# A change to a kernel

A Trainium2 kernel in raw Bass. Each change is traced through the code before it is run; then its result is given, and at the end why.

## The inputs

From the reference program:

~~~python
kernel_name = 'mk_macaron_d1_jaxref_r8_d07b52'
~~~

The reference program's inputs, by name, type and shape:

~~~text
L0_attn_x: float32 [4, 1024, 128]
L0_attn_w_qkv: float32 [128, 384]
L0_attn_w_proj: float32 [128, 128]
L0_ffn_router_w: float32 [128, 14]
L0_ffn_rms_w: float32 [14, 128]
L0_ffn_w1: float32 [14, 128, 256]
L0_ffn_w2: float32 [14, 256, 128]
L0_ffn_rms_w_s: float32 [2, 128]
L0_ffn_w1_s: float32 [2, 128, 256]
L0_ffn_w2_s: float32 [2, 256, 128]
~~~

## The kernel

This version passes the check below. Parts that the changes do not touch are left out, as marked.

~~~python
import math
from contextlib import ExitStack
import concourse.bass as bass
import numpy as np
from concourse import mybir
from concourse.alu_op_type import AluOpType as ALU
F32 = mybir.dt.float32
BF16 = mybir.dt.bfloat16
U32 = mybir.dt.uint32
I32 = mybir.dt.int32
ACT = mybir.ActivationFunctionType
AXX = mybir.AxisListType.X
P = 128
BATCH, SEQ, D = 4, 1024, 128
HEADS, DH = 16, 8
HID = 256
E_ROUTED, E_SHARED = 14, 2
EXPERTS = E_ROUTED + E_SHARED
LN_EPS, RMS_EPS, GATE_EPS = 1e-5, 1.1920929e-07, 1e-9
TILES = BATCH * SEQ // P
BT = SEQ // P
CT = 4
CHUNK = CT * P
CHUNKS = TILES // CT
HALVES = [(e, half) for e in range(E_ROUTED, EXPERTS) for half in range(2)]
NH = len(HALVES)
SHARED = NH * CHUNKS // 2
RING = 4
GROUPS = 2
GT = TILES // GROUPS
GC = CHUNKS // GROUPS
TOP_K = 2
RTILES = (TOP_K * GT * P + E_ROUTED * (P - 1)) // P
PAIRS = (RTILES + 1) // 2
RTILES = 2 * PAIRS
RS = 16
UNROLL = 4
LOOPS = (5, 2)
ROUTED = GROUPS * PAIRS
LATE = SHARED + ROUTED
BLOCK = 4
BLOCKS = GT // BLOCK
GH = 4
UNITS = HEADS // GH
PARTS = 3
TERMS = PARTS * PARTS * DH
PASS1_ROWS = TERMS + PARTS
PASS2_ROWS = PASS1_ROWS + PARTS
HALF = 512
VW = DH + 1
MASKED = -1e30
STEPS = [(jt, max(HALF * ih, P * jt), HALF * (ih + 1) - max(HALF * ih, P * jt), ih)
         for ih in range(2) for jt in range(4 * (ih + 1))]
NS = len(STEPS)
LAST_OF_HALF = {0: 3, 1: NS - 1}
def first_pass_banks():
    banks = []
    for it in range(BT):
        if it >= 4:
            banks += [([(h, it, 0, HALF)], 0) for h in range(GH)]
        width = P * (it % 4 + 1)
        each = {1: 4, 2: 2, 3: 1, 4: 1}[it % 4 + 1]
        for h0 in range(0, GH, each):
            banks.append(([(h, it, HALF * (it // 4), width) for h in range(h0, h0 + each)], it // 4))
    return banks
BANKS = first_pass_banks()
NB = len(BANKS)
BANKS_IN = [3, 3, 3, 3, 4, 4, 3, 3, 2, 3, 4, 3]
AHEAD = 8
EARLY = sum(BANKS_IN[AHEAD:])
assert sum(BANKS_IN) == NB
def banks_at(s):
    if s < AHEAD:
        first = EARLY + sum(BANKS_IN[:s])
        return range(first, first + BANKS_IN[s]), 1
    first = sum(BANKS_IN[AHEAD:s])
    return range(first, first + BANKS_IN[s]), 2
TURN = 6
FIRST_STEPS = [(0, 0, s) for s in range(TURN)]
BODY_STEPS = ([(0, 0, s) for s in range(TURN, NS)] + [(0, g, s) for g in range(1, UNITS) for s in range(NS)]
              + [(1, 0, s) for s in range(TURN)])
LAST_STEPS = BODY_STEPS[:-TURN]
def uses_at(g, s):
# ... lines 84 to 94 left out
    if g == 2 and s == 0:
        at.append("v1")
    return at
NEXT_BATCHS = ("xn0", "xn1", "q0", "q1", "k0", "k1", "v0", "v1")
START = [(0, 0, 0, n) for n in (*NEXT_BATCHS, "max")]
USES = [(db, g, s, n) for db, g, s in BODY_STEPS for n in uses_at(g, s)]
USES_LAST = [(db, g, s, n) for db, g, s in LAST_STEPS for n in uses_at(g, s)
             if n not in NEXT_BATCHS and (g, s, n) != (UNITS - 1, 8, "max")]
END = [(1, 0, 1, "o1"), (1, 0, 2, "att0"), (1, 0, 3, "att1"), (1, 0, 4, "proj0"), (1, 0, 5, "proj1")]
def numbered(uses, g, s, db=0):
    return [(i, n) for i, (d, ug, us, n) in enumerate(uses) if (d, ug, us) == (db, g, s)]
CHOOSE_AT = [1, 2, 3, 4, 5]
PLACE_AT = [8, 9, 10, 11, 12]
EXPS_AT = 4
RANKS_CHUNK = [4, 4]
RANKS_AT = 6
ADD_AT = [8, 9, 12, 13, 15, 16, 18, 19]
STATS_PAIRS = [17, 18]
NORMED_AT = 20
PROLOGUE_PAIRS = [21, 22]
STEPS_ADD_AT = [0, 0, 1, 1, 2, 3, 4, 5]
PROLOGUE_LATE = len(NEXT_BATCHS) - len(PROLOGUE_PAIRS)
LATE_ADD_AT = [8, 9, 12, 13, 15]
Q_PARTS_FROM, K_PARTS_FROM = 1, 5
POOLS_BATCH = 2
POOLS_CHUNKS = range(POOLS_BATCH * BT // CT, (POOLS_BATCH + 1) * BT // CT)
STATS_AT = [7, 8, 9, 10]
NORM_TILES = BT // len(STATS_AT)
NORMED_IN = [3, 3, 2]
def build(nc, x, x_rows, w_qkv, w_proj, router_w, rms_w, w1, w2, rms_w_s, w1_s, w2_s, alibi, out):
    ctx = ExitStack()
    with ctx:
        def sb(name, shape, dt=F32):
            return ctx.enter_context(nc.sbuf_tensor(name, shape, dt))
        def sem(name):
            return ctx.enter_context(nc.semaphore(name))
        xs = sb("xs", [P, TILES, D])
        w12 = sb("w12", [P, EXPERTS, 2 * HID])
        w1s = w12[:, :, 0:HID]
        w2s = w12[:, :, HID:2 * HID].rearrange("p e (c d) -> p e c d", d=D)
        wr = sb("wr", [P, E_ROUTED])
        rms_rows = sb("rms_rows", [EXPERTS, D])
        rms_cols = sb("rms_cols", [P, EXPERTS])
        wqkv = sb("wqkv", [P, 3 * D])
        wproj = sb("wproj", [P, D])
        ident = sb("ident", [P, P])
        identb = sb("identb", [P, P], BF16)
        maskb = sb("maskb", [P, P], BF16)
        experts_row = sb("experts_row", [P, E_ROUTED])
        minus_half = sb("minus_half", [P, GT])
        ln_eps = sb("ln_eps", [P, GT])
        one = sb("one", [P, 1])
        stats = sb("stats", [P, GT, 6])
        mv = sb("mv", [P, TILES, 2])
        var_eps = sb("var_eps", [P, GT])
        rstd = sb("rstd", [P, GT])
        ms = sb("ms", [P, GT])
        rr = sb("rr", [P, TILES])
        inv_rms = sb("inv_rms", [P, TILES])
        xT2 = [sb(f"xT{i}", [P, CHUNK]) for i in range(2)]
        work = sb("work", [P, 2 * RING, CHUNK])
        th = [work[:, i, :] for i in range(RING)]
        uu = [work[:, RING + i, :] for i in range(RING)]
        mx8 = sb("mx8", [P, GT, 8])
# ... lines 159 to 183 left out
        def table(*dims, rows=P):
            at = taken[0]
            taken[0] += int(np.prod(dims))
            assert taken[0] <= 4 * SEQ
            flat = region_a[0:rows, :, :].rearrange("p a n -> p (a n)")[:, at:taken[0]]
            if len(dims) == 2:
                return flat.rearrange("p (a b) -> p a b", b=dims[1])
            return flat.rearrange("p (a b c) -> p a b c", b=dims[1], c=dims[2])
        lg = table(GT, E_ROUTED)
        below = table(GT, E_ROUTED + 1)
# ... lines 194 to 209 left out
        def xh_tile(t):
            return xh[:, (t + GT) % TILES, :]
# ... lines 212 to 224 left out
        ks = [sb(f"ks{g}", [PASS2_ROWS, GH, SEQ], BF16) for g in range(UNITS - 1)] + [late_rows[:, 1]]
        ONES_FROM = 64
# ... lines 227 to 236 left out
        sorted_x = [nc.dram_tensor(f"sorted_x{i}", [RTILES * P, D], F32, kind="Internal").ap()
                    for i in range(GROUPS)]
        sorted_y = [nc.dram_tensor(f"sorted_y{i}", [RTILES * P, D], F32, kind="Internal").ap()
                    for i in range(GROUPS)]
        q_scr = nc.dram_tensor("q_scr", [5, DH, HEADS, SEQ], BF16, kind="Internal").ap()
        k_scr = nc.dram_tensor("k_scr", [PARTS, DH, HEADS, SEQ], BF16, kind="Internal").ap()
        a_scr = nc.dram_tensor("a_scr", [PARTS, HEADS, SEQ], BF16, kind="Internal").ap()
        m_scr = nc.dram_tensor("m_scr", [2, PARTS, GH, BT, P], BF16, kind="Internal").ap()
        banks = ctx.enter_context(nc.psum_tensor("banks", [P, 8, 512], F32))
# ... lines 246 to 252 left out
        ps_1 = [banks[:, 4 + i, :] for i in range(2)]
# ... lines 254 to 313 left out
        s_b1 = sem("a_first_pass_bank")
        s_red = sem("a_first_pass_reduced")
# ... lines 316 to 324 left out
        def _(sp):
            def load_batch(b):
                sp.dma_start(xs[:, b * BT:(b + 1) * BT, :], x[:, b * BT:(b + 1) * BT, :]).then_inc(s_x[b], 16)
            for b in range(GT // BT):
                load_batch(b)
            for dst, src in ((wr[:, :], router_w),
                             (rms_rows[0:E_ROUTED, :], rms_w), (rms_rows[E_ROUTED:EXPERTS, :], rms_w_s),
                             (w1s[:, E_ROUTED:EXPERTS, :], w1_s.rearrange("e d f -> d e f")),
                             *[(w2s[:, E_ROUTED:EXPERTS, c, :], w2_s[:, c * P:(c + 1) * P, :].rearrange(
                                 "e p d -> p e d")) for c in range(2)]):
                sp.dma_start(dst, src).then_inc(s_wsh, 16)
            for b in range(GT // BT, BATCH):
                load_batch(b)
            def fill(i):
                for at in range(0, RTILES, TILES):
                    n = min(TILES, RTILES - at)
                    sp.dma_start(sorted_x[i][at * P:(at + n) * P, :], x_rows[0:n * P, :]).then_inc(s_fill[i], 16)
            fill(0)
            for dst, src in ((w1s[:, 0:E_ROUTED, :], w1.rearrange("e d f -> d e f")),
                             *[(w2s[:, 0:E_ROUTED, c, :], w2[:, c * P:(c + 1) * P, :].rearrange(
                                 "e p d -> p e d")) for c in range(2)]):
                sp.dma_start(dst, src).then_inc(s_wrt, 16)
            fill(1)
            for dst, src in ((wqkv[:, :], w_qkv), (wproj[:, :], w_proj)):
                sp.dma_start(dst, src).then_inc(s_wat, 16)
            sp.dma_start(al[0:HEADS, :], alibi).then_inc(s_al, 16)
            def write_bias():
                sp.wait_ge(s_alp, 1)
                sp.dma_start(a_scr.rearrange("c h n -> h c n"), ap[0:HEADS, :, :]).then_inc(s_alw, 16)
                sp.wait_ge(s_alw, 16)
                sp.wait_ge(s_ones, 1)
                for g in range(UNITS - 1):
                    bias_rows(g)
            def bias_rows(g):
                sp.dma_start(ks[g][TERMS:PASS1_ROWS, :, :],
                             a_scr[:, g * GH:(g + 1) * GH, :]).then_inc(s_alr, 16)
            def write_parts(b):
                sp.wait_ge(s_parts, 2 * b + 1)
                for c in range(5):
                    sp.dma_start(q_scr[c].rearrange("d h n -> h d n"), qp[:, c % PARTS, :]).then_inc(s_pw, 16)
                sp.wait_ge(s_parts, 2 * b + 2)
                for c in range(PARTS):
                    sp.dma_start(k_scr[c].rearrange("d h n -> h d n"), kp[:, c, :]).then_inc(s_pw, 16)
                sp.wait_ge(s_pw, 128 * b + 128)
            def load_rows(g):
                for a in range(PARTS):
                    rows = slice(a * PARTS * DH, (a + 1) * PARTS * DH)
                    for dst, src in ((qs[g], q_scr[a:a + PARTS]), (ks[g], k_scr)):
                        sp.dma_start(dst[rows, :, :], src[:, :, g * GH:(g + 1) * GH, :].rearrange(
                            "c d h n -> (c d) h n")).then_inc(s_rows[g], 16)
            def max_rows(b, g):
                u = b * UNITS + g
                sp.wait_ge(s_mp, u + 1)
                sp.dma_start(m_scr[g % 2].rearrange("c h t p -> (h t) c p"), mp[:, :, :]).then_inc(s_mw, 16)
                sp.wait_ge(s_mw, 16 * u + 16)
                sp.dma_start(qs[g][PASS1_ROWS:PASS2_ROWS, :, :],
                             m_scr[g % 2].rearrange("c h t p -> c h (t p)")).then_inc(s_mrow, 16)
            def rows_of(b, g, before):
                sp.wait_ge(s_pv, 2 + (before * UNITS + g + 1) * NS)
                load_rows(g)
            def pairs(f):
                o = ffn[f]
                def load(r, i, k):
                    q0 = r * PAIRS + k
                    if k >= 2 or r:
                        sp.wait_ge(o.pt, UNROLL * i + q0 - 1)
                    rows = sorted_x[r].rearrange("(j t p) d -> j p t d", p=P, t=2)
                    sp.dma_start(xld[q0 % 2][:, :, :], rows[bass.ds(UNROLL * i + k, 1)].rearrange(
                        "j p t d -> (j p) t d")).then_inc(o.xl[q0 % 2], 16)
                for r in range(GROUPS):
                    sp.wait_ge(o.sc[r], 16 * TOP_K * GT)
                    load(r, 0, 0)
                    load(r, 0, 1)
                    with sp.Fori(0, LOOPS[r]) as i:
                        for k in range(UNROLL):
                            load(r, i, k + 2)
# ... lines 401 to 407 left out
            max_rows(0, 0)
            sp.wait_ge(ffn[0].add, GROUPS * BLOCKS)
            for rows in (qs[UNITS - 1][TERMS:PASS1_ROWS], ks[UNITS - 1][PASS1_ROWS:PASS2_ROWS]):
                sp.dma_start(rows, ks[0][PASS1_ROWS:PASS2_ROWS, :, :]).then_inc(s_alr, 16)
            bias_rows(UNITS - 1)
            load_rows(UNITS - 1)
            with sp.Fori(0, BATCH - 1) as b:
                max_rows(b, 1)
                max_rows(b, 2)
# ... lines 417 to 423 left out
            for g in range(1, UNITS):
                max_rows(BATCH - 1, g)
            pairs(1)
            for t in range(0, TILES, BLOCK):
                sp.wait_ge(ffn[1].add, t // BLOCK + 1)
                sp.dma_start(out[:, t:t + BLOCK, :], xs[:, t:t + BLOCK, :]).then_inc(s_out, 16)
            sp.wait_ge(s_out, 16 * (TILES // BLOCK))
        @block.gpsimd
        def _(pool):
            nc.gpsimd.memset(ident[:, :], 0.0)
            pool.drain()
            nc.gpsimd.affine_select(out=ident[:, :], in_=ident[:, :], compare_op=ALU.not_equal, fill=1.0,
                                    base=0, pattern=[[-1, P]], channel_multiplier=1)
            pool.drain().then_inc(s_id, 1)
            nc.gpsimd.memset(identb[:, :], 0.0)
            nc.gpsimd.memset(maskb[:, :], 0.0)
            nc.gpsimd.memset(minus_half[:, :], -0.5)
            nc.gpsimd.memset(ln_eps[:, :], LN_EPS)
            nc.gpsimd.memset(one[:, :], 1.0)
            nc.gpsimd.memset(tri[:, :], 1.0)
            nc.gpsimd.memset(onesb[:, :], 1.0)
            nc.gpsimd.memset(ones_e[:, :], 1.0)
            nc.gpsimd.memset(go_on[:, :, :], 1.0)
            nc.gpsimd.iota(experts_row[:, :], pattern=[[1, E_ROUTED]], base=0, channel_multiplier=0,
                           allow_small_or_imprecise_dtypes=True)
            nc.gpsimd.iota(hundreds[:, :], pattern=[[P, GT]], base=0, channel_multiplier=0,
                           allow_small_or_imprecise_dtypes=True)
            nc.gpsimd.iota(tiles_row[:, :], pattern=[[1, RTILES]], base=0, channel_multiplier=0,
                           allow_small_or_imprecise_dtypes=True)
            pool.drain()
            nc.gpsimd.affine_select(out=identb[:, :], in_=identb[:, :], compare_op=ALU.not_equal, fill=1.0,
                                    base=0, pattern=[[-1, P]], channel_multiplier=1)
            nc.gpsimd.affine_select(out=tri[:, :], in_=tri[:, :], compare_op=ALU.is_gt, fill=0.0,
                                    base=0, pattern=[[1, P]], channel_multiplier=-1)
            nc.gpsimd.memset(go_on[:, :, 0:1], 0.0)
            nc.gpsimd.affine_select(out=maskb[:, :], in_=maskb[:, :], compare_op=ALU.is_ge, fill=MASKED,
                                    base=0, pattern=[[-1, P]], channel_multiplier=1)
            pool.drain().then_inc(s_c, 1)
            def powers(t0, n, rms):
                v = slice(t0, t0 + n)
                w = slice(0, n)
                nc.gpsimd.tensor_tensor(var_eps[:, w], mv[:, v, 1], ln_eps[:, w], ALU.add)
                pool.drain()
                nc.gpsimd.tensor_tensor(rstd[:, w], var_eps[:, w], minus_half[:, w], ALU.pow)
                pool.drain()
                if not rms:
                    return
                nc.gpsimd.tensor_tensor(ms[:, w], mv[:, v, 1], rstd[:, w], ALU.mult)
                pool.drain()
                nc.gpsimd.tensor_tensor(ms[:, w], ms[:, w], rstd[:, w], ALU.mult)
                pool.drain()
                nc.gpsimd.tensor_scalar(ms[:, w], ms[:, w], RMS_EPS, None, ALU.add)
                pool.drain()
                nc.gpsimd.tensor_tensor(rr[:, v], ms[:, w], minus_half[:, w], ALU.pow)
                pool.drain()
                nc.gpsimd.tensor_tensor(inv_rms[:, v], ms[:, w], rr[:, v], ALU.mult)
                pool.drain()
                nc.gpsimd.tensor_tensor(rr[:, v], rr[:, v], rstd[:, w], ALU.mult)
                pool.drain()
            def ffn_norms(f):
                o = ffn[f]
                for b in range(BATCH):
                    pool.wait_ge(o.mv, b + 1)
                    powers(b * BT, BT, True)
                    if b != POOLS_BATCH:
                        pool.drain().then_inc(o.rr, 1)
                        continue
                    if f:
                        pool.wait_ge(s_free, 1 + len(START) + (BATCH - 1) * len(USES) + len(USES_LAST) + len(END))
                    for c in range(b * BT // CT, (b + 1) * BT // CT):
                        for t in range(c * CT, (c + 1) * CT):
# ... lines 495 to 497 left out
            def scatter(f, r):
                o = ffn[f]
                pool.wait_ge(o.pos, r + 1)
                pool.wait_ge(s_fill[r], 16 * -(-RTILES // TILES))
                for t in range(GT):
                    for k in range(TOP_K):
                        nc.gpsimd.indirect_dma_start(
                            out=sorted_x[r], out_offset=bass.IndirectOffsetOnAxis(ap=pos[r][:, k, t:t + 1], axis=0),
                            in_=xh_tile(r * GT + t), in_offset=None).then_inc(o.sc[r], 16)
            def gather(f, r):
                o = ffn[f]
                for i in range(2):
                    pool.wait_ge(o.ys[i], 16 + 16 * sum(q % 2 == i for q in range((r + 1) * PAIRS)))
                for t in range(GT):
                    for k in range(TOP_K):
                        nc.gpsimd.indirect_dma_start(
                            out=got[r][:, k, t, :], out_offset=None, in_=sorted_y[r],
                            in_offset=bass.IndirectOffsetOnAxis(ap=pos[r][:, k, t:t + 1], axis=0),
                            ).then_inc(o.got[r][t // BLOCK], 16)
            def split(src, parts, tmp, n):
                nc.gpsimd.tensor_tensor(parts[:n, 0, :], src[:n, :], one[:n, :].to_broadcast([n, SEQ]), ALU.mult)
                pool.drain()
                nc.gpsimd.tensor_tensor(tmp[:n, :], src[:n, :], parts[:n, 0, :], ALU.subtract)
                pool.drain()
                nc.gpsimd.tensor_copy(parts[:n, 1, :], tmp[:n, :])
                pool.drain()
                nc.gpsimd.tensor_tensor(parts[:n, 2, :], tmp[:n, :], parts[:n, 1, :], ALU.subtract)
            def values(b):
                v = vst[:, :, :].rearrange("p t (h d) -> p t h d", d=DH)
                for jt in range(BT):
                    if not isinstance(b, int):
                        pool.wait_ge(s_pv, 2 + b * UNITS * NS - (BT - 1 - jt))
                    nc.gpsimd.tensor_tensor(vaug[:, jt, :, 0:DH], v[:, jt, :, :],
                                            one[:, :].unsqueeze(2).to_broadcast([P, HEADS, DH]),
                                            ALU.mult).then_inc(s_va, 1)
            def norm(b):
                pool.wait_ge(s_mv, b + 1)
                powers(0, BT, False)
                pool.drain().then_inc(s_rr, 1)
            def make_parts(b, base, names):
                at = {n: i for i, (_, _, _, n) in enumerate(names)}
                pool.wait_ge(s_free, base + at["q1"] + 2)
                pool.wait_ge(s_pw, 128 * b)
                split(qf, qp, rest, P)
                pool.drain().then_inc(s_parts, 1)
                pool.wait_ge(s_free, base + at["k1"] + 2)
                split(kf, kp, rest, P)
                pool.drain().then_inc(s_parts, 1)
            def ones(g):
                pool.drain()
                nc.gpsimd.memset(ks[g][ONES_FROM:PASS2_ROWS, :, :], 1.0)
                nc.gpsimd.memset(qs[g][ONES_FROM:PASS2_ROWS, :, :], 1.0)
# ... lines 550 to 561 left out
            norm(0)
            pool.wait_ge(s_free, 1 + len(START) - 1)
            values(0)
            gather(0, 1)
            with pool.Fori(0, BATCH - 1) as b:
                norm(b + 1)
                make_parts(b + 1, len(START) + b * len(USES), USES)
                pool.wait_ge(s_free, 2 + len(START) + b * len(USES) + [u[3] for u in USES].index("v1"))
                values(b + 1)
            ffn_norms(1)
# ... lines 572 to 576 left out
        def _(act):
            def transposed(f, i):
                o = ffn[f]
                act.wait_ge(o.xt, i + 1)
                if i < CHUNKS:
                    nc.scalar.activation(xT[i], ps_t[i % 2], ACT.Copy).then_inc(o.xts, 1)
                else:
                    act.wait_ge(o.h, LATE + NH * (i - CHUNKS - 1) if i >= CHUNKS + 2 else SHARED)
                    nc.scalar.activation(xT[i % 2], ps_t[0], ACT.Copy).then_inc(o.xts, 1)
            def exps(f, r):
                act.wait_ge(ffn[f].lgs, r + 1)
                nc.scalar.activation(ex[:, :, :], below[:, :, :], ACT.Exp).then_inc(ffn[f].ex, 1)
            def run_ffn(f, prologue=False):
                o = ffn[f]
                def tanh(n):
                    act.wait_ge(o.h, n + 1)
                    nc.scalar.activation(th[n % RING], ps_h[n % RING], ACT.Tanh, scale=0.5).then_inc(o.t, 1)
                for c in range(GC, CHUNKS):
                    if c == RANKS_CHUNK[f]:
# ... lines 596 to 601 left out
                def bring(r, i, k):
                    q0 = r * PAIRS + k
                    act.wait_ge(o.pt, UNROLL * i + q0 + 1)
                    act.wait_ge(o.h, SHARED + UNROLL * i + q0 - 1)
                    nc.scalar.activation(xTp[q0 % 2][:, :], ps_tp[q0 % 2][:, 0:2 * P],
                                         ACT.Copy).then_inc(o.pe, 1)
                def pair_tanh(r, i, k):
                    q0 = r * PAIRS + k
                    act.wait_ge(o.h, SHARED + UNROLL * i + q0 + 1)
                    nc.scalar.activation(th[q0 % 2], ps_h[q0 % 2], ACT.Tanh, scale=0.5).then_inc(o.t, 1)
                def out_rows(r, i, k):
                    q0 = r * PAIRS + k
                    act.wait_ge(o.used, RING + SHARED + UNROLL * i + q0 + 1)
                    act.wait_ge(o.ys[q0 % 2], 16 * (UNROLL // 2 * i + q0 // 2 + 1))
                    nc.scalar.activation(ysb[q0 % 2].rearrange("p t d -> p (t d)"),
                                         ps_y[q0 % 2][:, 0:2 * D], ACT.Copy).then_inc(o.ye, 1)
                def store(r, i, k):
                    q0 = r * PAIRS + k
                    act.wait_ge(o.ye, 2 + UNROLL * i + q0 + 1)
                    rows = sorted_y[r].rearrange("(j t p) d -> j p t d", p=P, t=2)
                    act.dma_start(rows[bass.ds(UNROLL * i + k, 1)].rearrange("j p t d -> (j p) t d"),
                                  ysb[q0 % 2][:, :, :]).then_inc(o.ys[q0 % 2], 16)
# ... lines 624 to 645 left out
                for m in range(SHARED):
# ... lines 647 to 649 left out
                    if prologue and m < PROLOGUE_LATE:
                        i = len(PROLOGUE_PAIRS) + m
                        use(None, 0, i, START[i][3])
            def use(b, base, i, name):
                if name[:-1] not in ("xn", "q", "k", "v", "att"):
                    return
                j = int(name[-1])
                cols = slice(j * 512, (j + 1) * 512)
                act.wait_ge(s_use, base + i + 1)
                if name[:-1] == "q" and b is not None:
                    act.wait_ge(s_parts, 2 * b + 2)
# ... lines 661 to 674 left out
            def output(u, ih):
                act.wait_ge(s_pv, 2 + u * NS + LAST_OF_HALF[ih] + 1)
                nc.scalar.activation(oT[ih][:, :], ps_o, ACT.Copy).then_inc(s_ot, 1)
            def steps(b0, span, uses):
                base = len(START) + b0 * len(USES)
                before = []
                for db, g, s in span:
                    b = b0 + db
                    u = b * UNITS + g
                    jt, i0, w, ih = STEPS[s]
                    for pair in range(2):
                        n = u * 2 * NS + 2 * s + pair
                        act.wait_ge(s_s, n + 1)
                        if pair == 0:
                            act.wait_ge(s_pv, u * NS + s + 1)
                        nc.scalar.activation(pT[s % 2][pair][:, :, 0:w], ps_s[pair][:, :, 0:w],
                                             ACT.Exp).then_inc(s_e, 1)
                        if pair == 1:
                            if s == LAST_OF_HALF[0] + 1:
                                output(u, 0)
                            if s == 0 and (g or not isinstance(b, int) or b):
                                output(u - 1, 1)
                        if pair == 0:
                            for i, name in before:
                                use(b0, base, i, name)
                    before = numbered(uses, g, s, db)
                for i, name in before:
                    use(b0, base, i, name)
# ... lines 703 to 716 left out
        def _(dve):
# ... lines 718 to 727 left out
            def scale_weights(experts):
                for e in experts:
                    nc.vector.tensor_scalar(w1s[:, e, :], w1s[:, e, :], rms_cols[:, e:e + 1], None, ALU.mult)
                dve.drain()
            def statistics(t0, n, to):
                for t in range(n):
                    nc.vector.bn_stats(stats[:, to % GT + t, :], xs[:, bass.ds(t0 + t, 1), :])
                dve.drain()
                for t in range(n):
                    nc.vector.bn_aggr(mv[:, to + t, :], stats[:, to % GT + t, :])
            def batch_stats(f, b):
                statistics(b * BT, BT, b * BT)
                dve.drain().then_inc(ffn[f].mv, 1)
            def chunk_normed(f, c):
                b = c * CT // BT
                dve.wait_ge(ffn[f].rr, b + 1 if b < POOLS_BATCH else b)
                for t in range(c * CT, (c + 1) * CT):
                    nc.vector.tensor_scalar(xh_tile(t), xs[:, t, :], mv[:, t, 0:1], rr[:, t:t + 1],
                                            ALU.subtract, ALU.mult)
                dve.drain().then_inc(ffn[f].xh, 1)
            def add_part(f, r, i):
                j, k = i // TOP_K, i % TOP_K
                dve.wait_ge(ffn[f].got[r][j], 16 * TOP_K * BLOCK)
                dve.drain()
                for t in range(BLOCK * j, BLOCK * (j + 1)):
                    rows = xs[:, r * GT + t, :]
                    nc.vector.scalar_tensor_tensor(rows, got[r][:, k, t, :], gates[r][:, k, t:t + 1],
                                                   rows, ALU.mult, ALU.add)
                if k == TOP_K - 1:
                    dve.drain().then_inc(ffn[f].add, 1)
            def run_ffn(f, prologue=False):
                o = ffn[f]
                def by_tile(a):
                    return a.rearrange("p e t -> p t e")
# ... lines 762 to 799 left out
                def flat(a):
                    return a[:, :, :].rearrange("p e t -> p (e t)")
# ... lines 802 to 858 left out
                def activations(n, slot):
                    dve.wait_ge(o.t, n + 1)
                    nc.vector.scalar_tensor_tensor(uu[slot], th[slot], 1.0, ps_h[slot],
                                                   ALU.add, ALU.mult).then_inc(o.u, 1)
                def add_shared(c, n):
                    dve.drain()
                    dve.wait_ge(o.used, RING + n)
                    rows = xs[:, c * CT:(c + 1) * CT, :]
                    nc.vector.scalar_tensor_tensor(rows, ps_y[0].rearrange("p (t d) -> p t d", t=CT), 0.25,
                                                   rows, ALU.mult, ALU.add).then_inc(o.acc, 1)
                def shared_activations(n):
                    dve.wait_ge(o.used, n + 1)
                    activations(n, n % RING)
# ... lines 872 to 889 left out
                def pair_weights(r, i, k):
                    q0 = r * PAIRS + k
                    both = dve.value_load(pair_e[r][0:1, bass.ds(UNROLL * i + k, 1)],
                                          min_val=0, max_val=EXPERTS * E_ROUTED - 1)
                    es = both % EXPERTS, both // EXPERTS
                    dve.wait_ge(o.used, RING + SHARED + UNROLL * i + q0 - UNROLL + 1)
                    for a in range(2):
                        last = nc.vector.tensor_copy(w12c[q0 % UNROLL][:, a:a + 1, :],
                                                     w12[:, bass.ds(es[a], 1), :])
                    last.then_inc(o.w1, 1)
                def pair_activations(r, i, k):
                    q0 = r * PAIRS + k
                    dve.wait_ge(o.used, RING + SHARED + UNROLL * i + q0 - 1)
                    activations(SHARED + UNROLL * i + q0, q0 % 2)
                for r in range(GROUPS):
                    for k in range(UNROLL - 1):
                        pair_weights(r, 0, k)
                    with dve.Fori(0, LOOPS[r]) as i:
                        for k in range(UNROLL):
                            pair_activations(r, i, k)
                            pair_weights(r, i, k + UNROLL - 1)
                    for k in range(UNROLL * LOOPS[r], PAIRS):
# ... lines 912 to 918 left out
                        if prologue and r == GROUPS - 1 and k in STATS_PAIRS:
                            at = STATS_PAIRS.index(k) * BT // len(STATS_PAIRS)
                            statistics(at, BT // len(STATS_PAIRS), at)
                            if k == STATS_PAIRS[-1]:
                                dve.drain().then_inc(s_mv, 1)
                        if prologue and r == GROUPS - 1 and k == NORMED_AT:
                            normed(0)
                for m in range(SHARED):
# ... lines 927 to 929 left out
                    if prologue:
                        for kind, first in (("q", Q_PARTS_FROM), ("k", K_PARTS_FROM)):
                            if first <= m < first + 4:
                                first_parts(kind, m - first)
                    for i in range(len(LATE_ADD_AT)):
                        if f and m == LATE_ADD_AT[i]:
                            add_part(f, 1, i)
                add_shared(CHUNKS - 1, LATE + SHARED)
                if f:
                    for i in range(len(LATE_ADD_AT), TOP_K * BLOCKS):
                        add_part(f, 1, i)
            def normed(b, first=0, n=BT):
                if first == 0:
                    dve.wait_ge(s_rr, b + 1)
                for t in range(first, first + n):
                    nc.vector.tensor_scalar(xn[:, t, :], xs[:, bass.ds(b * BT + t, 1), :],
                                            mv[:, t, 0:1], rstd[:, t:t + 1], ALU.subtract, ALU.mult)
                if first + n == BT:
                    dve.drain().then_inc(s_xn, 1)
            def reduce_bank(u, parity, n):
                pieces, half = BANKS[n]
                h0, it, _, w = pieces[0]
                dst = (nmax1[:, h0:h0 + len(pieces), it - 4] if half
                       else nmax[parity][:, h0:h0 + len(pieces), it])
                dve.wait_ge(s_b1, u * NB + n + 1)
                nc.vector.tensor_reduce(
                    dst, ps_1[n % 2][:, 0:len(pieces) * w].rearrange("p (h j) -> p h j", j=w),
                    axis=AXX, op=ALU.max, negate=True).then_inc(s_red, 1)
            def join_maxima(parity):
                m = nmax[parity]
                dve.drain()
                nc.vector.tensor_tensor(m[:, :, 4:8], m[:, :, 4:8], nmax1[:, :, :], ALU.min)
                dve.drain().then_inc(s_max, 1)
            def use(b, base, i, g, name, u_next):
                if name[:-1] not in ("o", "proj") and name != "max":
                    return
                dve.wait_ge(s_use, base + i + 1)
                if name == "max":
                    if u_next is not None:
                        dve.wait_ge(s_mw, 16 * u_next)
                    m = ps_m[0:GH * BT, 0:P]
# ... lines 971 to 989 left out
                else:
                    rows = xs[:, bass.ds(b * BT + 4 * int(name[-1]), 4), :]
                    nc.vector.tensor_tensor(rows, ps_m.rearrange("p (t d) -> p t d", t=4), rows,
                                            ALU.add).then_inc(s_free, 1)
            def first_parts(kind, part):
                src, parts = (qf, qp) if kind == "q" else (kf, kp)
# ... lines 996 to 1009 left out
            def steps(b0, span, uses, last=False):
                base = len(START) + b0 * len(USES)
                before = []
                for db, g, s in span:
                    b = b0 + db
                    u = b * UNITS + g
                    banks_now, ahead = banks_at(s)
                    if last and g + ahead >= UNITS:
                        banks_now = []
                    for n in banks_now:
                        reduce_bank(u + ahead, (g + ahead) % 2, n)
                    if s == AHEAD - 1 and len(banks_now):
                        join_maxima((g + 1) % 2)
                    for i, name in numbered(uses, g, s, db):
                        use(b0, base, i, g, name, u + 1)
                    if g == 0 and s in STATS_AT and not last:
                        at = STATS_AT.index(s) * NORM_TILES
                        statistics((b + 1) * BT + at, NORM_TILES, at)
                        if s == STATS_AT[-1]:
                            dve.drain().then_inc(s_mv, 1)
                    if g == 1 and s < len(NORMED_IN) and not last:
                        normed(b + 1, sum(NORMED_IN[:s]), NORMED_IN[s])
                    for i in range(TOP_K * BLOCKS):
                        if not uses and s == STEPS_ADD_AT[i]:
                            add_part(0, 1, i)
                    if last and g == 1 and s == 0:
                        batch_stats(1, 0)
                        batch_stats(1, 1)
                    if last and g == 2 and s < GC:
                        if s == 0:
                            dve.wait_ge(s_parts, 2 * BATCH)
                            dve.wait_ge(s_va, BT * BATCH)
                        chunk_normed(1, s)
                    if last and g == 3 and s == 0:
                        batch_stats(1, 2)
                for args in before:
                    use(*args)
            for b in range(GT // BT):
                dve.wait_ge(s_x[b], 16)
# ... lines 1049 to 1055 left out
            for c in range(GC):
                chunk_normed(0, c)
            for b in range(GT // BT, BATCH):
                dve.wait_ge(s_x[b], 16)
                batch_stats(0, b)
            dve.wait_ge(s_c, 1)
            run_ffn(0, True)
            nc.vector.memset(ps_o, 0.0).then_inc(s_oz, 1)
            for n in range(NB):
                reduce_bank(0, 0, n)
            join_maxima(0)
            use(0, 0, len(START) - 1, 0, "max", None)
            for n in range(EARLY):
                reduce_bank(1, 1, n)
            steps(0, FIRST_STEPS, [])
            with dve.Fori(0, BATCH - 1) as b:
                steps(b, BODY_STEPS, USES)
            steps(BATCH - 1, LAST_STEPS, USES_LAST, True)
            for i, (_, _, _, name) in enumerate(END):
                use(BATCH - 1, len(START) + (BATCH - 1) * len(USES) + len(USES_LAST), i, 0, name, None)
            dve.drain()
            batch_stats(1, BATCH - 1)
            run_ffn(1)
        @block.tensor
        def _(pe):
            mm = nc.tensor.matmul
            pe.wait_ge(s_id, 1)
            pe.wait_ge(s_wsh, 16 * 6)
            nc.tensor.transpose(ps_t[0][:, 0:EXPERTS], rms_rows[:, :], ident[0:EXPERTS, 0:EXPERTS]
                                ).then_inc(s_rmsT, 1)
            pe.wait_ge(s_wready, 1)
            def transposes(f, i):
# ... lines 1088 to 1091 left out
                else:
                    pe.wait_ge(o.xh, c + 1 if c < POOLS_CHUNKS.start else c + 1 - len(POOLS_CHUNKS))
                if i >= 2:
                    pe.wait_ge(o.xts, i - 1 if i < CHUNKS else i)
# ... lines 1096 to 1099 left out
            def logits(f, c):
                pe.wait_ge(ffn[f].xts, c + 1)
                if c == GC:
                    pe.wait_ge(ffn[f].lgs, 1)
                for t in range(CT):
                    at = (c * CT + t) * RS
                    last = mm(ps_l[:, at:at + E_ROUTED], xT[c][:, t * P:(t + 1) * P],
                              wr[:, :], start=True, stop=True)
                last.then_inc(ffn[f].lg, 1)
            def head(f):
                transposes(f, 0)
                for c in range(GC):
                    if c + 1 < GC:
                        transposes(f, c + 1)
                    logits(f, c)
            def run_ffn(f, prologue=False):
                o = ffn[f]
                def hidden(n, x_from):
                    pe.wait_ge(o.u, n + 1)
                    e, half = HALVES[(n if n < SHARED else n - LATE) % NH]
                    mm(ps_h[n % RING], w1s[:, e, half * P:(half + 1) * P], x_from,
                       start=True, stop=True).then_inc(o.h, 1)
                def product(n):
                    m = n if n < SHARED else n - LATE + SHARED
# ... lines 1124 to 1135 left out
                def ranks(r):
                    pe.wait_ge(o.cho, r + 1)
                    if r:
                        pe.wait_ge(o.pos, r)
                    c = chosen[:, :, :].rearrange("p e t -> p (e t)")
                    w = E_ROUTED * GT
                    mm(ps_r[:, 0:w], tri[:, :], c, start=True, stop=True)
                    mm(ps_r[:, 256:256 + w], onesb[:, :], c, start=True, stop=True).then_inc(o.cnt, 1)
                pe.wait_ge(s_c, 1)
                for c in range(GC, CHUNKS):
# ... lines 1146 to 1161 left out
                def pair_transposes(r, i, k):
                    q0 = r * PAIRS + k
                    pe.wait_ge(o.xl[q0 % 2], 16 * (UNROLL // 2 * i + q0 // 2 + 1))
                    if k >= 2 or r:
                        pe.wait_ge(o.pe, UNROLL * i + q0 - 1)
                    for t in range(2):
                        last = nc.tensor.transpose(ps_tp[q0 % 2][:, t * P:(t + 1) * P], xld[q0 % 2][:, t, :],
                                                   ident[:, :])
                    last.then_inc(o.pt, 1)
                def pair_hidden(r, i, k):
                    q0 = r * PAIRS + k
                    pe.wait_ge(o.pe, UNROLL * i + q0 + 1)
                    pe.wait_ge(o.w1, UNROLL * i + q0 + 1)
                    pe.wait_ge(o.u, RING + SHARED + UNROLL * i + q0 - 1)
                    for half in range(2):
                        for a in range(2):
                            at = (2 * half + a) * P
                            last = mm(ps_h[q0 % 2][:, at:at + P],
                                      w12c[q0 % UNROLL][:, a, half * P:(half + 1) * P],
                                      xTp[q0 % 2][:, a * P:(a + 1) * P], start=True, stop=True)
                    last.then_inc(o.h, 1)
                def pair_products(r, i, k):
                    q0 = r * PAIRS + k
                    pe.wait_ge(o.ye, UNROLL * i + q0 + 1)
                    pe.wait_ge(o.u, RING + SHARED + UNROLL * i + q0 + 1)
                    for a in range(2):
                        for half in range(2):
                            at = (2 * half + a) * P
                            last = mm(ps_y[q0 % 2][:, a * D:(a + 1) * D], uu[q0 % 2][:, at:at + P],
                                      w12c[q0 % UNROLL][:, a, HID + half * D:HID + (half + 1) * D],
                                      start=(half == 0), stop=(half == 1))
                    last.then_inc(o.used, 1)
# ... lines 1194 to 1198 left out
                for r in range(GROUPS):
                    pair_transposes(r, 0, 0)
                    pair_transposes(r, 0, 1)
                    pair_hidden(r, 0, 0)
                    with pe.Fori(0, LOOPS[r]) as i:
                        for k in range(UNROLL):
                            pair_transposes(r, i, k + 2)
# ... lines 1206 to 1221 left out
                for m in range(SHARED):
                    if m % NH == 0 and m // NH + 1 < GC:
                        transposes(f, CHUNKS + m // NH + 1)
                    if prologue and m < PROLOGUE_LATE:
                        i = len(PROLOGUE_PAIRS) + m
                        use(0, 0, i, START[i][3], 0, 0)
                    if m + 2 < SHARED:
                        if (m + 2) % NH == 0:
                            pe.wait_ge(o.xts, CHUNKS + (m + 2) // NH + 1)
                        hidden(LATE + m + 2, xT[(m + 2) // NH % 2])
                    product(LATE + m)
            def first_pass(u, b, g, n):
                pieces, half = BANKS[n]
                if n == 0:
                    pe.wait_ge(s_rows[g], 16 * 2 * PARTS * (b + 1))
                    if g == UNITS - 1:
                        pe.wait_ge(s_alr, 16 * (UNITS + 2))
                pe.wait_ge(s_red, u * NB + n + 1)
                for j, (h, it, j0, w) in enumerate(pieces):
                    dst = ps_1[n % 2][:, j * w:(j + 1) * w]
                    diagonal = j0 + w == (it + 1) * P
                    last = mm(dst, qs[g][0:PASS1_ROWS, h, it * P:(it + 1) * P],
                              ks[g][0:PASS1_ROWS, h, j0:j0 + w], start=True, stop=not diagonal)
                    if diagonal:
                        last = mm(dst[:, w - P:w], identb[:, :], maskb[:, :], start=False, stop=True)
                last.then_inc(s_b1, 1)
            def scores(u, g, s, pair):
                jt, i0, w, ih = STEPS[s]
                pe.wait_ge(s_e, u * 2 * NS + 2 * s + pair + 1)
                for j in range(2):
                    h = 2 * pair + j
                    diagonal = i0 == jt * P
                    last = mm(ps_s[pair][:, j, 0:w], ks[g][:, h, jt * P:(jt + 1) * P],
                              qs[g][:, h, i0:i0 + w], start=True, stop=not diagonal)
                    if diagonal:
                        last = mm(ps_s[pair][:, j, 0:P], maskb[:, :], identb[:, :], start=False, stop=True)
                last.then_inc(s_s, 1)
            def weigh(u, b, g, s):
                jt, i0, w, ih = STEPS[s]
                if jt == 0:
                    pe.wait_ge(s_ot, 2 * u + ih + 1)
                if g == 0 and s <= LAST_OF_HALF[0] or g == 0 and jt > LAST_OF_HALF[0]:
                    pe.wait_ge(s_va, BT * b + jt + 1)
                pe.wait_ge(s_e, 2 + u * 2 * NS + 2 * s + 2)
                for h in range(GH):
                    last = mm(ps_o[32 * h:32 * h + VW, i0 - HALF * ih:HALF],
                              vaug[:, jt, g * GH + h, :], pT[s % 2][h // 2][:, h % 2, 0:w],
                              start=(jt == 0), stop=(s == LAST_OF_HALF[ih]))
                last.then_inc(s_pv, 1)
            def use(b, base, i, name, u, g):
                kind, j = (name, 0) if name == "max" else (name[:-1], int(name[-1]))
                cols = slice(512 * j, 512 * (j + 1))
# ... lines 1274 to 1277 left out
                if kind == "o":
                    pe.wait_ge(s_ot, 1 + 2 * u + j + 1)
                pe.wait_ge(s_free, base + i + 1)
                if kind in ("xn", "att"):
                    src = xn if kind == "xn" else att
# ... lines 1283 to 1285 left out
                elif kind in ("q", "k"):
                    at = 0 if kind == "q" else D
                    last = mm(ps_m, wqkv[:, at:at + D], xnT[:, cols], start=True, stop=True)
                elif kind in ("v", "proj"):
                    src, w = (xnT, wqkv[:, 2 * D:]) if kind == "v" else (attT, wproj[:, :])
                    for t in range(4):
                        last = mm(ps_m[:, t * D:(t + 1) * D], src[:, (4 * j + t) * P:(4 * j + t + 1) * P], w,
                                  start=True, stop=True)
                elif kind == "max":
                    last = nc.tensor.transpose(ps_m[0:GH * BT, 0:P],
# ... lines 1296 to 1300 left out
                last.then_inc(s_use, 1)
            def steps(b0, span, uses, last=False):
                base = len(START) + b0 * len(USES)
                for db, g, s in span:
                    b = b0 + db
                    u = b * UNITS + g
                    s1, g1 = (s + 1, g) if s + 1 < NS else (0, (g + 1) % UNITS)
                    u1 = u if s + 1 < NS else u + 1
                    more = not (last and g == UNITS - 1 and s == NS - 1)
                    todo, ahead = banks_at(s)
                    if last and g + ahead >= UNITS:
                        todo = []
                    gb, bb = (g + ahead) % UNITS, b + (g + ahead) // UNITS
                    for n in todo[0:1]:
                        first_pass(u + ahead, bb, gb, n)
                    if more and s1 == 0:
                        pe.wait_ge(s_mrow, 16 * (u1 + 1))
                    if more:
                        scores(u1, g1, s1, 0)
                    for n in todo[1:2]:
                        first_pass(u + ahead, bb, gb, n)
                    if more:
                        scores(u1, g1, s1, 1)
                    for n in todo[2:3]:
                        first_pass(u + ahead, bb, gb, n)
                    for i, name in numbered(uses, g, s, db):
                        if name == "max":
                            use(0, base, i, name, u + 1, g + 1)
                        elif name in ("o0", "o1"):
                            use(0, base, i, name, u if name == "o0" else u - 1, 0)
                        else:
                            use(b + 1, base, i, name, 0, 0)
                    weigh(u, b, g, s)
                    for n in todo[3:]:
                        first_pass(u + ahead, bb, gb, n)
# ... lines 1336 to 1353 left out
            for i, (_, _, _, name) in enumerate(END):
                use(0, len(START) + (BATCH - 1) * len(USES) + len(USES_LAST), i, name,
                    BATCH * UNITS - 1, 0)
                if i == 0:
                    pe.wait_ge(s_red, 2 + BATCH * UNITS * NB)
                    pe.wait_ge(s_e, 2 + 2 * BATCH * UNITS * NS)
                if i < GC:
                    transposes(1, i)
# ... lines 1362 to 1364 left out
def kernel(L0_attn_x, L0_attn_w_qkv, L0_attn_w_proj, L0_ffn_router_w, L0_ffn_rms_w, L0_ffn_w1,
# ... lines 1366 to 1374 left out
    for name, a in (("x", L0_attn_x), ("w_qkv", L0_attn_w_qkv), ("w_proj", L0_attn_w_proj),
# ... lines 1376 to 1380 left out
        aps.append(nc.dram_tensor(name, a.shape, mybir.dt.from_np(a.dtype), kind="ExternalInput").ap())
    out = nc.dram_tensor("out", (BATCH, SEQ, D), F32, kind="ExternalOutput").ap()
    def by_tile(a):
        return a.rearrange("b (t p) d -> p (b t) d", p=P)
# ... lines 1385 to 1388 left out
~~~

## The check

Each version is built for the chip and then run in the instruction-level simulator with its race detector on. The run must end, and the outputs must be finite and agree with the reference within bounds. A version can fail by a data race, a semaphore race, a deadlock, NaN or inf, wrong values, a read of memory that it has not written, or a refusal by the build. The simulator fills memory that was never written with NaN and refuses most reads of bytes that still belong to an earlier tile.

## Change 1, to the kernel above

~~~diff
--- before.py
+++ after.py
@@ -140,6 +140,7 @@
         ident = sb("ident", [P, P])
         identb = sb("identb", [P, P], BF16)
         maskb = sb("maskb", [P, P], BF16)
+        maskf = sb("maskf", [P, HALF])
         experts_row = sb("experts_row", [P, E_ROUTED])
         minus_half = sb("minus_half", [P, GT])
         ln_eps = sb("ln_eps", [P, GT])
@@ -437,6 +438,7 @@
             pool.drain().then_inc(s_id, 1)
             nc.gpsimd.memset(identb[:, :], 0.0)
             nc.gpsimd.memset(maskb[:, :], 0.0)
+            nc.gpsimd.memset(maskf[:, :], 0.0)
             nc.gpsimd.memset(minus_half[:, :], -0.5)
             nc.gpsimd.memset(ln_eps[:, :], LN_EPS)
             nc.gpsimd.memset(one[:, :], 1.0)
@@ -458,6 +460,8 @@
             nc.gpsimd.memset(go_on[:, :, 0:1], 0.0)
             nc.gpsimd.affine_select(out=maskb[:, :], in_=maskb[:, :], compare_op=ALU.is_ge, fill=MASKED,
                                     base=0, pattern=[[-1, P]], channel_multiplier=1)
+            nc.gpsimd.affine_select(out=maskf[:, HALF - P:HALF], in_=maskf[:, HALF - P:HALF], compare_op=ALU.is_ge,
+                                    fill=MASKED, base=0, pattern=[[-1, P]], channel_multiplier=1)
             pool.drain().then_inc(s_c, 1)
             def powers(t0, n, rms):
                 v = slice(t0, t0 + n)
@@ -948,10 +952,17 @@
                     dve.drain().then_inc(s_xn, 1)
             def reduce_bank(u, parity, n):
                 pieces, half = BANKS[n]
-                h0, it, _, w = pieces[0]
+                h0, it, j0, w = pieces[0]
                 dst = (nmax1[:, h0:h0 + len(pieces), it - 4] if half
                        else nmax[parity][:, h0:h0 + len(pieces), it])
                 dve.wait_ge(s_b1, u * NB + n + 1)
+                if j0 + w == (it + 1) * P:
+                    for i in range(len(pieces)):
+                        last = nc.vector.tensor_tensor_reduce(
+                            ps_1[n % 2][:, i * w:(i + 1) * w], ps_1[n % 2][:, i * w:(i + 1) * w], maskf[:, HALF - w:HALF], scale=-1.0,
+                            scalar=-MASKED, op0=ALU.add, op1=ALU.min, accum_out=dst[:, i:i + 1])
+                    last.then_inc(s_red, 1)
+                    return
                 nc.vector.tensor_reduce(
                     dst, ps_1[n % 2][:, 0:len(pieces) * w].rearrange("p (h j) -> p h j", j=w),
                     axis=AXX, op=ALU.max, negate=True).then_inc(s_red, 1)
@@ -1030,7 +1041,7 @@
                     if g == 1 and s < len(NORMED_IN) and not last:
                         normed(b + 1, sum(NORMED_IN[:s]), NORMED_IN[s])
                     for i in range(TOP_K * BLOCKS):
-                        if not uses and s == STEPS_ADD_AT[i]:
+                        if span is FIRST_STEPS and s == STEPS_ADD_AT[i]:
                             add_part(0, 1, i)
                     if last and g == 1 and s == 0:
                         batch_stats(1, 0)
@@ -1068,7 +1079,7 @@
             for n in range(EARLY):
                 reduce_bank(1, 1, n)
             steps(0, FIRST_STEPS, [])
-            with dve.Fori(0, BATCH - 1) as b:
+            for b in range(BATCH - 1):
                 steps(b, BODY_STEPS, USES)
             steps(BATCH - 1, LAST_STEPS, USES_LAST, True)
             for i, (_, _, _, name) in enumerate(END):
@@ -1239,11 +1250,8 @@
                 pe.wait_ge(s_red, u * NB + n + 1)
                 for j, (h, it, j0, w) in enumerate(pieces):
                     dst = ps_1[n % 2][:, j * w:(j + 1) * w]
-                    diagonal = j0 + w == (it + 1) * P
                     last = mm(dst, qs[g][0:PASS1_ROWS, h, it * P:(it + 1) * P],
-                              ks[g][0:PASS1_ROWS, h, j0:j0 + w], start=True, stop=not diagonal)
-                    if diagonal:
-                        last = mm(dst[:, w - P:w], identb[:, :], maskb[:, :], start=False, stop=True)
+                              ks[g][0:PASS1_ROWS, h, j0:j0 + w], start=True, stop=True)
                 last.then_inc(s_b1, 1)
             def scores(u, g, s, pair):
                 jt, i0, w, ih = STEPS[s]
~~~

### Trace

1. The diff, hunk by hunk.
- Hunk 1: new SBUF tensor `maskf`, [128, 512] fp32.
- Hunk 2: GpSimd memset of `maskf` to 0.0.
- Hunk 3: `affine_select` on `maskf[:, 384:512]` with fill `MASKED`, ahead of the `s_c` increment.
- Hunk 4: `reduce_bank` on diagonal banks issues one `tensor_tensor_reduce` per piece, in place on `ps_1[n % 2]` (banks 4, 5), accumulating into `nmax` or `nmax1`; the last carries `s_red`.
- Hunk 5: the condition for `add_part(0, 1, i)` becomes `span is FIRST_STEPS`.
- Hunk 6: the vector engine's `Fori` becomes a Python loop, `b` = 0, 1, 2.
- Hunk 7: `first_pass` drops the mask matmul; each matmul has `start=True, stop=True`.

2. Space. `maskf` adds 512 × 4 = 2048 bytes per partition. The allocations in lines 159 to 236 are left out, so the total cannot be formed. The printed part: `xs` 16 KiB, `w12` 32 KiB, `work` 16 KiB, three `ks` of 4 × 1024 × 2 = 8 KiB each, likely three `qs` alike. A refusal for space does not follow from the printed lines.

3. Writers of `maskf`. The memset stands before the existing `pool.drain()` after the three `iota` calls; the `affine_select` follows that drain. All 512 columns are written. `pool.drain().then_inc(s_c, 1)` follows the select. Is the vector engine's first read ordered after it? `dve.wait_ge(s_c, 1)` stands before `run_ffn(0, True)`, and the first `reduce_bank(0, 0, n)` comes later. That wait orders the read. The neighbouring selects on `maskb`, `tri`, `identb` touch other tensors.

4. Mask orientation. The removed matmul had stationary `identb` and moving `maskb`, so it added `maskb[p, j]` at query row p, column j of the last 128 columns. The new select has the same `pattern=[[-1, P]]`, `channel_multiplier=1`, `base=0`, `is_ge` on a 128-column slice: 0 where p − j ≥ 0, −1e30 elsewhere. `maskf[:, HALF - w:HALF]` has w columns whose last 128 are the triangle and whose earlier ones are 0. For w = 128: columns 384 to 512; w = 384: 128 to 512; w = 512: all. Same sum as before.

5. Which banks are diagonal, by `first_pass_banks`.
- it = 0: one bank, 4 pieces, j0 = 0, w = 128; 0 + 128 = 128, diagonal; `dst = nmax[parity][:, 0:4, 0]`.
- it = 1: two banks of 2 pieces, w = 256. it = 2: four banks, w = 384. it = 3: four banks, w = 512. Banks 0 to 10, all diagonal.
- it = 4: banks 11 to 14 have j0 = 0, w = 512, and 512 ≠ 640, so the old `tensor_reduce` runs. Bank 15 has j0 = 512, w = 128, 640 = 640, diagonal, `half` = 1, `dst = nmax1[:, 0:4, 0]`.
- it = 7: last bank j0 = 512, w = 512, 1024 = 8 × 128; `dst = nmax1[:, 3:4, 3]`.
- Count: 11 + 5 + 6 + 8 + 8 = 38 = sum of `BANKS_IN`.
All pieces of one bank share it, j0, w, so testing `pieces[0]` suffices. `dst[:, i:i + 1]` is a [128, 1] view, one head each, and i × w + w ≤ 512 in every case.

6. Values. The operands read as out = (score + mask) × −1, reduced by min from the initial value 1e30. The minimum of −(score + mask) is −max(score + mask), which the old `op=ALU.max, negate=True` wrote. Masked elements give about +1e30, finite in fp32; each row has its diagonal element unmasked, so the minimum is an ordinary score. `join_maxima` takes `ALU.min` of two negated maxima, unchanged. The exact argument semantics of `tensor_tensor_reduce` are not printed, and the Trainium skill does not say; the reading above is from the names.

7. Operand legality. One tensor input is in PSUM, the other in SBUF. The Trainium skill, PSUM — Partial Sum Buffer, allows a VectorE instruction at most one PSUM tensor input and PSUM writes of 4-byte types; `banks` is F32. Output and first input are the identical range, and two-port modes need SBUF operands. All operands start at partition 0. Only one SBUF tensor input exists, so the quadrant hang does not arise.

8. The vector engine now writes `ps_1`. Is that ordered against TensorE? Before: `dve.wait_ge(s_b1, u * NB + n + 1)`, met by the last matmul of that bank; the same page states that matmuls complete in program order, so all pieces have landed. After: `pe.wait_ge(s_red, u * NB + n + 1)`. The final wait `2 + BATCH * UNITS * NB` shows a pre-increment of 2 (its line is left out). So for global bank m, the wait m + 1 needs m − 1 reductions, banks 0 to m − 2; bank m − 2 is the previous user of the slot. For m = 2: value 3, bank 0 reduced. For m = 38 (u = 1, n = 0): value 39, 37 reductions, through bank 36, slot 0. NB is even, so parity holds across units. Each bank still increments `s_red` once and `s_b1` once.

9. With four pieces only the last instruction increments `s_red`. Can pieces 0 to 2 still be writing when TensorE restarts? The PSUM page states the VectorE queue is strict FIFO, and the increment is on the engine instruction that was issued last. This reliance is new for this bank but rests on that statement. The four instructions write disjoint columns and disjoint `dst` elements, so no same-engine read-after-write arises between them. The Trainium skill, VectorE: DVE Perf Modes, notes that an accumulator output is two instructions; where the builder attaches `then_inc` is not shown. Either placement follows the PSUM access or sits on it.

10. Readers of `nmax`, `nmax1`. `join_maxima` begins with `dve.drain()`, which covers the accumulator writes, and ends with a drain carrying `s_max`. The destinations and their timing equal the old ones, so the ordering against the "max" transpose is unchanged.

11. Written-bits. Each piece's matmul has `start=True` and nothing accumulates now, so it overwrites the vector engine's negated data. The removed matmul held no wait; its increment moves to the remaining `last`. `identb` and `maskb` remain in use in `scores`.

12. Hunk 5. Before, `not uses` held only for `steps(0, FIRST_STEPS, [])`; `USES` and `USES_LAST` are indexed and summed as non-empty. `span is FIRST_STEPS` holds for that same call. Eight `add_part` calls at s = 0, 0, 1, 1, 2, 3, 4, 5, as before.

13. Hunk 6. `b` is now an int. The vector `steps` has no `isinstance` test in printed lines; part of its `use` (971 to 989) is left out. Wait values: b = 0, g = 1, ahead 1 gives u + ahead = 2, wait 76 + n + 1; b = 2, db = 1, g = 0 gives u = 12. These equal the register values. `bass.ds` with ints is already called by `normed(0)` and `batch_stats`. With static addresses, are same-engine hazards on `xs` exposed? "proj" of batch b adds into rows of batch b; `statistics` and `normed` read batch b + 1. At db = 1, g = 0, s < 6, no `STATS_AT` step falls. `stats` reuse is separated by the drain inside `statistics` and the later drains; `mv[:, 0:8]` is written behind the drain carrying `s_mv`. The same "o" parts already run with static values in `LAST_STEPS`, and the "proj" parts in `END`. Other engines keep their loops; only semaphore counts couple them, and these are unchanged.

14. Weighing. No fault follows from the printed lines. Residual risks, in order of meeting: a build refusal for the 2 KiB or for the new instruction's operands; then its value semantics. The riskiest new access is the vector write into `ps_1`, closed by `pe.wait_ge(s_red, u * NB + n + 1)` before and `dve.wait_ge(s_b1, ...)` after the matmuls. The forecast is a pass.

Verdict before the run: it passes the check (chance of passing: 66 in 100).

### Result

The version passed the check. It also gave the right result on a Trainium2 chip.

## Why change 1 passed

A near version failed with a data race:

~~~text
RaceCondition: Single-core race (core 0)
WRITE(unused) without proper synchronization with prior op WRITE(unused) which is DVE instruction #469, but this WRITE is only synchronized with DVE instructions through #468.
Prior Instruction I-4979 : DVE TENSOR_TENSOR_REDUCE_ADD_MIN wait:S[a_first_pass_bank]>=1 out=[dt.float32@unused_set:[[512, 128], [1, 128]], dt.float32@nmax0_set:[[32, 128], [8, 1]]] in=[dt.float32@banks_set+2048:[[4096, 128], [1, 128]], dt.float32@maskf_set+384:[[512, 128], [1, 128]], 1000000000000000000000000000000, -1] isa_opcode=174 verify=True op_name=TENSOR_TENSOR_REDUCE_ADD_MIN rd1_en=True subdim=0 shape=CustomDveShape.TTSS imm2=0.0 row=1 perf_max=0 stateful=False 
[cut]
~~~

From that version to this one:

~~~diff
--- before.py
+++ after.py
@@ -142,5 +142,4 @@
         maskb = sb("maskb", [P, P], BF16)
         maskf = sb("maskf", [P, HALF])
-        unused = sb("unused", [P, HALF])
         experts_row = sb("experts_row", [P, E_ROUTED])
         minus_half = sb("minus_half", [P, GT])
@@ -961,5 +960,5 @@
                     for i in range(len(pieces)):
                         last = nc.vector.tensor_tensor_reduce(
-                            unused[:, 0:w], ps_1[n % 2][:, i * w:(i + 1) * w], maskf[:, HALF - w:HALF], scale=-1.0,
+                            ps_1[n % 2][:, i * w:(i + 1) * w], ps_1[n % 2][:, i * w:(i + 1) * w], maskf[:, HALF - w:HALF], scale=-1.0,
                             scalar=-MASKED, op0=ALU.add, op1=ALU.min, accum_out=dst[:, i:i + 1])
                     last.then_inc(s_red, 1)
~~~

The riskiest place is the elementwise output of `tensor_tensor_reduce`, an instruction needed only for its `accum_out`. The loop `for i in range(len(pieces))` issues up to four of them with no wait or drain between, so their outputs must not overlap. This version writes piece i to `ps_1[n % 2][:, i * w:(i + 1) * w]`: for bank 0, w = 128, columns 0, 128, 256, 384 onward, all disjoint. The slot's next use comes behind `pe.wait_ge(s_red, u * NB + n + 1)` and `dve.wait_ge(s_b1, u * NB + n + 1)`.

The near version sent every piece to `unused[:, 0:w]`. The message names I-4979: wait `a_first_pass_bank` >= 1, 128 columns, `maskf_set+384`, out `unused` and `nmax0`, input `banks_set+2048` (PSUM bank 4, column 0), so piece 0 of bank 0, unit 0. The later instruction is cut, but it is a write to `unused`, the diff shows this loop as the only writer of `unused`, and piece 1 follows with no wait or drain.

The rule comes from the message: two writes to the same bytes need synchronization even when both are on the vector engine. The Trainium skill, PSUM — Partial Sum Buffer, calls the VectorE queue strict FIFO and names no such hazard; the diff shows no read of `unused`, so the failure is likely the checker's only (chip: not run). The passing version was also right on a chip.

The trace in hindsight. Step 9 decided it: "disjoint columns and disjoint `dst` elements", though it named only read-after-write; the hazard that disjointness removes is write-after-write. Step 8 closed the reuse of the slot.

Step 13 words one order wrongly: a batch's `bn_aggr` writes into `mv[:, 0:8]` come before the drain carrying its `s_mv`, not behind it; that drain orders them ahead of their readers. 

Counts hold: 11 + 5 + 6 + 8 + 8 = 38 banks; wait 76 + n + 1 for u + ahead = 2.

Resting on left-out lines or a guess: step 2 (space total), step 6 (operand meaning from names), step 8 (pre-increment of 2 inferred), step 9 (placement of `then_inc`), steps 12 and 13 (`uses_at`, `use`). The pass settles space, build legality and values; the chip run confirms the values.

To carry over. When a reduce becomes several back-to-back VectorE instructions with an unwanted elementwise output, check that those outputs are disjoint or separated by a drain or wait; a shared scratch destination is reported as a write-write race.
